# A change to a kernel

A Trainium2 kernel in raw Bass. Each change is traced through the code before it is run; then its result is given, and at the end why.

## The inputs

From the reference program:

~~~python
kernel_name = 'mk_seq_postln_d1_jaxref_r8_2f11e6'
_drawn_inputs = setup_inputs
def setup_inputs(seed: int=0):
    np.random.seed(seed)
    _w = jnp.asarray
    def _L0_attn_setup():
        import jax, jax.numpy as jnp
        import numpy as np
        EMBED = 128
        WIN = 128
        NUM_HEADS = 16
        HQ = 16
        HKV = 4
        HEAD_DIM = EMBED // NUM_HEADS
        G = HQ // HKV
        key = jax.random.key(seed)
        k = jax.random.split(key, 5)
        B, S = (1, 256)
        x = jax.random.normal(k[0], (B, S, EMBED), dtype=jnp.float32)
        Wq = jax.random.normal(k[1], (HQ * HEAD_DIM, EMBED), dtype=jnp.float32) * 0.02
        Wk = jax.random.normal(k[2], (HKV * HEAD_DIM, EMBED), dtype=jnp.float32) * 0.02
        Wv = jax.random.normal(k[3], (HKV * HEAD_DIM, EMBED), dtype=jnp.float32) * 0.02
        Wo = jax.random.normal(k[4], (EMBED, HQ * HEAD_DIM), dtype=jnp.float32) * 0.02
        return {'x': x, 'Wq': Wq, 'Wk': Wk, 'Wv': Wv, 'Wo': Wo}
    _L0_attn_in = _L0_attn_setup()
    def _L0_ffn_setup():
        import jax, jax.numpy as jnp
        import numpy as np
        TOP_K = 2
        key = jax.random.key(seed)
        ks = jax.random.split(key, 5)
        B, T, D, E, F = (2, 256, 128, 8, 256)
        scale_d = 1.0 / np.sqrt(D)
        scale_f = 1.0 / np.sqrt(F)
        return {'x': jax.random.normal(ks[0], (B, T, D), jnp.float32), 'kernel_router_DE': jax.random.normal(ks[1], (D, E), jnp.float32) * scale_d, 'kernel_gating_EDF': jax.random.normal(ks[2], (E, D, F), jnp.float32) * scale_d, 'kernel_up_EDF': jax.random.normal(ks[3], (E, D, F), jnp.float32) * scale_d, 'kernel_down_EFD': jax.random.normal(ks[4], (E, F, D), jnp.float32) * scale_f}
    _L0_ffn_in = _L0_ffn_setup()
    _d = {'L0_attn_x': _L0_attn_in['x'], 'L0_attn_Wq': _L0_attn_in['Wq'], 'L0_attn_Wk': _L0_attn_in['Wk'], 'L0_attn_Wv': _L0_attn_in['Wv'], 'L0_attn_Wo': _L0_attn_in['Wo'], 'L0_ffn_kernel_router_DE': _L0_ffn_in['kernel_router_DE'], 'L0_ffn_kernel_gating_EDF': _L0_ffn_in['kernel_gating_EDF'], 'L0_ffn_kernel_up_EDF': _L0_ffn_in['kernel_up_EDF'], 'L0_ffn_kernel_down_EFD': _L0_ffn_in['kernel_down_EFD']}
    _x0 = _d['L0_attn_x']
    _d['L0_attn_x'] = jax.random.normal(jax.random.fold_in(jax.random.key(seed), 1), (2, 2048, 128), dtype=_x0.dtype)
    del _x0
    return _d
def setup_inputs(seed=0):
    import zlib
    import numpy as np
    out = dict(_drawn_inputs(seed))
    spreads = {}
    factors = {'L0_attn_Wq': 8.0, 'L0_attn_Wk': 8.0, 'L0_attn_Wv': 2.886}
    for name, (base, spread) in spreads.items():
        noise = np.random.default_rng([zlib.crc32(name.encode()), seed]).standard_normal(out[name].shape)
        drawn = base * np.exp(spread * noise) if base else spread * noise
        out[name] = jnp.asarray(drawn.astype(out[name].dtype))
    for name, factor in factors.items():
        out[name] = (out[name] * factor).astype(out[name].dtype)
    return out
~~~

## The kernel

This version passes the check below. Parts that the changes do not touch are left out, as marked.

~~~python
from contextlib import ExitStack
import numpy as np
import concourse.bass as bass
from concourse import mybir
F32 = mybir.dt.float32
F32R = mybir.dt.float32r
BF16 = mybir.dt.bfloat16
I32 = mybir.dt.int32
ALU = mybir.AluOpType
ACT = mybir.ActivationFunctionType
AX = mybir.AxisListType
P = 128
D = 128
SEQ = 2048
NB = 2
TOK = NB * SEQ
NT = TOK // P
TPS = SEQ // P
KV, G, HD = 4, 4, 8
NR, NV = 2, 2
GT = 4 * P
NGR = TOK // GT
TC = G * P
E, F = 8, 256
FH = F // P
NH = E * FH
SCALE = 1.0 / float(np.sqrt(np.float32(HD)))
BIG = 1e30
EPS = 1e-5
RSQRT_SEED = 0x5F3759DF
KA, KB = 48, 50
RING = 8
RT_OPS = 23
RT_TILES = 8
LN2_OPS = 23
C_ID = 0
C_REV = C_ID + P
C_ADD = C_REV + E
C_DREP = C_ADD + 32
C_SEL = C_DREP + 32
C_VSEL = C_SEL + 2
C_BLK = C_VSEL + 2
C_ROW = C_BLK + 16
C_LO = C_ROW + 2
C_F32_END = C_LO + 2
C_ONEQ = C_F32_END
C_AL = C_ONEQ + P
C_AR = C_AL + 32
C_ONEK = C_AR + 32
C_BL = C_ONEK + P
C_BR = C_BL + 64
C_END = C_BR + 64
M_ONEQ, M_AL, M_AR, M_ONEK, M_BL, M_BR, M_END = (c - C_ONEQ for c in (C_ONEQ, C_AL, C_AR, C_ONEK, C_BL, C_BR, C_END))
FIRST = -2
def first_of_batch(t):
    return t % TPS == 0
def last_of_batch(t):
    return t % TPS == TPS - 1
def a_items(t):
    return [0, 1, 2, 3] + ([] if last_of_batch(t) else [4])
def b_items(t):
    return [i for i in range(5) if not (i == 0 and first_of_batch(t)) and not (i == 3 and last_of_batch(t))]
ITEMS = []
for s_ in range(FIRST, NT):
# ... lines 65 to 68 left out
AT = {it: n for n, it in enumerate(ITEMS)}
COUNT = {}
# ... lines 71 to 73 left out
N_A = sum(it[0] == "A" for it in ITEMS)
N_B = len(ITEMS) - N_A
def b_done(t):
    return COUNT["B", t, b_items(t)[-1]]
def rounds(t):
    full = [i for i in b_items(t) if i < 4]
    halves = ([] if first_of_batch(t) else [(4, 0)]) + ([] if last_of_batch(t) else [(4, 1)])
    pieces = [(i, None) for i in full] + halves
    if len(full) == 3:
        pieces = [(full[0], None), (full[1], None), (full[2], None), halves[0]]
    return [pieces[n:n + 2] for n in range(0, len(pieces), 2)]
ROUND_AT = {}
for t_ in range(NT):
    for n_ in range(len(rounds(t_))):
        ROUND_AT[t_, n_] = len(ROUND_AT) + 1
ITEM_ROUND = {}
for t_ in range(NT):
    for n_, pieces_ in enumerate(rounds(t_)):
        for i_, half_ in pieces_:
            ITEM_ROUND[t_, i_] = max(ITEM_ROUND.get((t_, i_), 0), ROUND_AT[t_, n_])
B_LIST = [it for it in ITEMS if it[0] == "B"]
def ln_group(s):
    m = (s - 5) // 4
    return m if (s - 5) % 4 == 0 and 0 <= m < NGR else None
def x_tile(s):
    t = s - 6
    return t if 0 <= t < NT else None
def lg_group(s):
    m = (s - 10) // 4
    return m if (s - 10) % 4 == 0 and 0 <= m < NGR else None
def rt_batch(s):
    m = (s - 15) // 8
    return m if (s - 15) % 8 in (0, 1) and 0 <= m < NT // RT_TILES else None
def projected(s):
    for n in range(1, NGR):
        for what, at in (("q", max(4 * n - 7, FIRST)), ("k", 4 * n - 5), ("v", 4 * n - 4)):
            if s == at:
                return n, what
    return None
TAIL_END = NT + 9
SMALL, STEP_OF = {}, {}
for s_ in range(FIRST, TAIL_END):
    if 0 <= s_ + 1 < NT:
        SMALL["nm", s_ + 1] = len(SMALL) + 1
    if x_tile(s_) is not None:
        SMALL["x1T", x_tile(s_)] = len(SMALL) + 1
    if projected(s_) is not None:
        SMALL[projected(s_)[::-1]] = len(SMALL) + 1
    if lg_group(s_) is not None:
        SMALL["lg", lg_group(s_)] = len(SMALL) + 1
    for key_ in SMALL:
        STEP_OF.setdefault(key_, s_)
def k_ready(n):
    return 5 * n + 4
def attention_moe(nc, x, xT, wq, wk, wv, wo, wr, wg, wu, wd, consts, out, q_scr):
    with ExitStack() as ctx:
        def sb(name, shape, dt=F32):
            return ctx.enter_context(nc.sbuf_tensor(name, shape, dt))
        def sem(name):
            return ctx.enter_context(nc.semaphore(name))
        cst = sb("cst", [P, C_F32_END])
        mraw = sb("mraw", [P, M_END])
        ident = cst[:, C_ID:C_ID + P]
# ... lines 137 to 141 left out
        wo_sb = sb("wo_sb", [P, D])
# ... lines 143 to 151 left out
        kt = sb("kt", [P, GT])
        q = sb("q", [P, 2, 4, TC], F32R)
        kx = sb("kx", [P, SEQ // 32, NV, 32], F32R)
        vx = sb("vx", [P, SEQ // 64, NR, 32])
        probs = sb("probs", [P, RING, NR, GT])
        mp = sb("mp", [P, 2, 2, NR, 4, NV])
        nmz = sb("nmz", [P, 2, P], F32R)
        stage = sb("stage", [4 * KV, 2, P], F32R)
        po = sb("po", [P, GT])
        rden = sb("rden", [P, P])
        attT = sb("attT", [P, P])
        st6 = sb("st6", [P, 4, 6])
        mv = sb("mv", [P, 2, 4, 2])
        nw = sb("nw", [P, 2, 3, 4])
        x1T = sb("x1T", [P, TOK])
        lgs = sb("lgs", [P, NT, E])
        rt = sb("rt", [P, 8, RT_TILES, E])
        rs = sb("rs", [P, 11, RT_TILES])
        wt = sb("wt", [P, NT, E])
        xh = sb("xh", [P, 2, GT], F32R)
# ... lines 172 to 180 left out
        pX = [ctx.enter_context(nc.psum_tensor(f"pX{i}", [P, 2, 512], F32)) for i in range(3)]
        pV = ctx.enter_context(nc.psum_tensor("pV", [P, 512], F32))
        pM = ctx.enter_context(nc.psum_tensor("pM", [P, 512], F32))
# ... lines 184 to 189 left out
        s_z = sem("s_z")
# ... lines 191 to 196 left out
        m_psum = sem("m_psum")
        m_evac = sem("m_evac")
# ... lines 199 to 208 left out
        nm_in = sem("nm_in")
# ... lines 210 to 212 left out
        oT_done = sem("oT_done")
        nd_psum = sem("nd_psum")
        den_done = sem("den_done")
        att_done = sem("att_done")
        y_psum = sem("y_psum")
        z_done = sem("z_done")
        st_done = sem("st_done")
        mv_done = sem("mv_done")
# ... lines 221 to 234 left out
        s_out = sem("s_out")
        def wait(eng, s, n):
            if n > 0:
                eng.wait_ge(s, n)
        def pair(item):
            return pX[AT[item] % 3]
        def wait_pair(eng, item):
            n = AT[item] - 3
            if n >= 0:
                old = ITEMS[n]
                eng.wait_ge(a_max if old[0] == "A" else exp_done, COUNT[old])
        def tile(t):
            return z[:, t, :]
        NORMS = 12
        MOE_STEPS = {max(2 * i - 1, 0): NT + i for i in range(TAIL_END - NT)}
        block = ctx.enter_context(nc.Block())
        @block.sync
        def _(sp):
            xg = xT.rearrange("d (n t) -> d n t", t=2 * GT)
            sp.dma_start(xt[:, 0, :], xg[:, 0, :]).then_inc(xt_in, 16)
            sp.dma_start(wq_sb[:], wq).then_inc(s_wq, 16)
            sp.dma_start(wk_sb[:], wk).then_inc(s_wk, 16)
            sp.dma_start(cst[:], consts[:, 0:C_F32_END]).then_inc(s_cst, 16)
            sp.dma_start(wv_sb[:], wv).then_inc(s_wv, 16)
            sp.wait_ge(xt_in, 16)
            sp.dma_start(xt[:, 1, :], xg[:, 1, :]).then_inc(xt_in, 16)
            def queries_out(n):
                scr = q_scr[n % 2]
                wait(sp, q_in, 96 * n)
                for j, src in enumerate((qh, ql)):
                    sp.wait_ge(q_split, 2 * n + j + 1)
                    for g in range(G):
                        sp.dma_start(scr[j].rearrange("a p c g t -> (a p) c g t")[:, :, g, :],
                                     src[32 * g:32 * g + 32, :].bitcast(F32).rearrange("p (c t) -> p c t", t=32)
                                     ).then_inc(q_out, 16)
            def queries_in(n):
                scr = q_scr[n % 2]
                sp.wait_ge(q_out, 128 * (n + 1))
                if n >= 2:
                    sp.wait_ge(b_psum, b_done(4 * (n - 2) + 3))
                for j, part in enumerate((0, 1, 0)):
                    for pr in range(NR):
                        row = 64 * pr + 16 * j
                        sp.dma_start(q[row:row + 16, n % 2].bitcast(F32).rearrange("p s c -> p (s c)"),
                                     scr[part, pr].rearrange("p c g t -> p (c g t)")).then_inc(q_in, 16)
            def step(s):
                if 0 <= s + 1 < NT:
                    a = s + 1
                    sp.wait_ge(m_evac, SMALL["nm", a])
                    wait(sp, nm_in, 64 * a)
                    for v in range(KV):
                        row = 64 * (v // 2) + KA + v % 2
                        sp.dma_start(
                            q[row:row + 1, (a // 4) % 2, a % 4, :].bitcast(F32).rearrange("o (c t) -> o c t", c=4),
                            stage[4 * v:4 * v + 4, a % 2, :].bitcast(F32)).then_inc(nm_in, 16)
                for n in range(1, NGR):
                    if s == max(4 * n - 6, FIRST):
                        queries_out(n)
                    if s == (-1 if n == 1 else 4 * n - 4):
                        queries_in(n)
                    if s == 4 * n - 4 and n + 1 < NGR:
                        sp.wait_ge(m_evac, SMALL["v", n])
                        sp.wait_ge(xt_in, 16 * (n + 1))
                        sp.dma_start(xt[:, (n + 1) % 2, :], xg[:, n + 1, :]).then_inc(xt_in, 16)
                if s == FIRST:
                    sp.dma_start(wo_sb[:], wo).then_inc(s_wts, 16)
                    sp.dma_start(wr_sb[:], wr).then_inc(s_wts, 16)
                    sp.dma_start(z[:], x.rearrange("(t p) d -> p t d", p=P)).then_inc(s_z, 16)
                    sp.dma_start(wd_sb[:], wd).then_inc(s_wd, 16)
                if 2 <= s < 10 and s % 2 == 0:
                    c = (s - 2) // 2
                    wait(sp, s_split, 2 * c)
                    sp.dma_start(raw[:], (wg, wu)[c // 2][:, (c % 2) * 1024:(c % 2 + 1) * 1024]).then_inc(s_raw, 16)
            queries_out(0)
# ... lines 309 to 312 left out
            for b in range(NGR):
                sp.wait_ge(ln2_ops, b * LN2_OPS + LN2_OPS)
                sp.dma_start(out.rearrange("(t p) d -> p t d", p=P)[:, b * 4:b * 4 + 4, :],
                             z[:, b * 4:b * 4 + 4, :]).then_inc(s_out, 16)
            sp.wait_ge(s_out, 16 * NGR)
        @block.gpsimd
        def _(pool):
            pool.memset(nmz[:].bitcast(F32), 0.0).then_inc(s_zero, 1)
            pool.memset(vx[:], 0.0).then_inc(s_zero, 1)
            def spread_keys(n, v):
                c0 = (16 * n) % (SEQ // 32)
                return pool.tensor_scalar(kx[:, c0:c0 + 16, v, :], kh[:].bitcast(F32).rearrange("p (c k) -> p c k", k=32),
                                          cst[:, C_ROW + v:C_ROW + v + 1], cst[:, C_SEL + v:C_SEL + v + 1],
                                          ALU.mult, ALU.add)
            def spread_values(n):
                if n >= 4:
                    t = min(4 * (n - 4) + 4, TPS - 1)
                    pool.wait_ge(pv_done, ROUND_AT[t, len(rounds(t)) - 1])
                c0 = (8 * n) % (SEQ // 64)
                pool.tensor_tensor(
                    vx[:, c0:c0 + 8, :, 0:16], vs[:].rearrange("p c (a e) -> p c a e", a=NR),
                    cst[:, C_BLK:C_BLK + 16].rearrange("p (c a e) -> p c a e", c=1, a=1).broadcast_to([P, 8, NR, 16]),
                    ALU.mult).then_inc(v_done, 1)
            def project(n, what):
                if what == "k":
                    done = k_ready(n - 1)
                    pool.wait_ge(m_evac, SMALL["k", n])
                    pool.wait_ge(k_ops, done)
                    pool.tensor_copy(kh[:], ks[:]).then_inc(k_ops, 1)
                    pool.wait_ge(k_ops, done + 1)
                    pool.tensor_scalar(kt[:], kh[:].bitcast(F32), cst[:, C_LO:C_LO + 1], None, ALU.mult).then_inc(k_ops, 1)
                    pool.wait_ge(k_ops, done + 2)
                    pool.tensor_tensor(kh[:], ks[:], kt[:], ALU.subtract).then_inc(k_ops, 1)
                    pool.wait_ge(k_ops, done + 3)
                    if n >= 4:
                        pool.wait_ge(b_psum, b_done(min(4 * (n - 4) + 4, TPS - 1)))
                    for v in range(NV):
                        spread_keys(n, v).then_inc(k_ops, 1)
                if what == "q":
                    pool.wait_ge(m_evac, SMALL["q", n])
                    pool.wait_ge(q_out, 128 * n)
                    pool.tensor_copy(qh[:], qs[:]).then_inc(q_split, 1)
                    pool.wait_ge(q_split, 2 * n + 1)
                    pool.tensor_tensor(ql[:], qs[:], qh[:].bitcast(F32), ALU.subtract).then_inc(q_split, 1)
                if what == "v":
                    pool.wait_ge(m_evac, SMALL["v", n])
                    spread_values(n)
# ... lines 360 to 382 left out
            def split_weights(c):
                hi, lo = ((gh, gl), (uh, ul))[c // 2]
                cols = slice((c % 2) * 1024, (c % 2 + 1) * 1024)
                pool.wait_ge(s_raw, 16 * c + 16)
                pool.tensor_copy(hi[:, cols], raw[:]).then_inc(s_split, 1)
                pool.wait_ge(s_split, 2 * c + 1)
                pool.tensor_tensor(lo[:, cols], raw[:], hi[:, cols].bitcast(F32), ALU.subtract).then_inc(s_split, 1)
            def split_tokens(b):
                pool.wait_ge(m_evac, SMALL["x1T", 4 * b + 3])
                if b >= 2:
                    pool.wait_ge(u_psum, (b - 1) * NH)
                cols = x1T[:, b * GT:(b + 1) * GT]
                pool.tensor_copy(xh[:, b % 2, :], cols).then_inc(xh_done, 1)
                pool.wait_ge(xh_done, b + 1)
                pool.tensor_tensor(xl[:, b % 2, :], cols, xh[:, b % 2, :].bitcast(F32),
                                   ALU.subtract).then_inc(xl_done, 1)
            def step(s):
                if projected(s) is not None:
                    project(*projected(s))
                if ln_group(s) is not None:
                    norm(ln_group(s))
                if 3 <= s < 11 and s % 2 == 1:
                    split_weights((s - 3) // 2)
                if s in (20, 21):
                    split_tokens(s - 20)
# ... lines 408 to 412 left out
        def _(pe):
            def q_cols(t, rows, pr, a, b):
                return q[64 * pr:64 * pr + rows, (t // 4) % 2, t % 4, a * P:b * P]
            def k_cols(rows, pr, a, b):
                return kx[64 * pr:64 * pr + rows, a:b].rearrange("p c v k -> p (c v k)")
            def mask_rows(pr, a, b):
                return mask[64 * pr:64 * pr + 64, a:b]
            def scores_a(t, i):
# ... lines 421 to 439 left out
                else:
# ... lines 441 to 445 left out
                    for pr in range(NR):
                        mm = pe.matmul(bank[:, pr, 0:256].rearrange("p (a k) -> p a k", k=32),
                                       mask_rows(pr, M_ONEQ, M_ONEQ + P),
                                       mask_rows(pr, M_AR, M_AR + 32).rearrange("p (o k) -> p o k", o=1).broadcast_to([64, 8, 32]),
                                       start=False, stop=True, skip_group_check=True)
                mm.then_inc(a_psum, 1)
            def scores_b(t, i):
                item = ("B", t, i)
# ... lines 454 to 457 left out
                wait_pair(pe, item)
                def triangle(pr, a, b, cols):
                    return pe.matmul(bank[:, pr, a * P:b * P].rearrange("p (c g t) -> p c g t", g=G, t=32),
                                     mask_rows(pr, M_ONEK, M_ONEK + P),
                                     mask_rows(pr, cols, cols + 32 * (b - a)).rearrange(
                                         "p (c o t) -> p c o t", o=1, t=32).broadcast_to([64, b - a, G, 32]),
                                     start=False, stop=True, skip_group_check=True)
# ... lines 465 to 475 left out
                else:
# ... lines 477 to 482 left out
                    for pr in range(NR):
                        mm = triangle(pr, 0 if left else 2, 4 if right else 2, M_BL if left else M_BR)
                mm.then_inc(b_psum, 1)
            def values(t, n):
                first = [True, True]
                if n == 0:
                    wait(pe, att_done, t)
                    need = t if last_of_batch(t) else t + 1
                    pe.wait_ge(v_done, need // 4 + 1)
                pieces = rounds(t)[n]
                pe.wait_ge(exp_done, max(COUNT["B", t, i] for i, half in pieces))
                c = 2 * (t % TPS)
                for part, (i, half) in enumerate(pieces):
                    if half is None:
                        chunk, cols = c + i - 1, slice(0, TC)
                    else:
                        chunk, cols = (c - 2, c + 3)[half], slice(256 * half, 256 * half + 256)
                    src = probs[:, (COUNT["B", t, i] - 1) % RING]
                    for pr in range(NR):
                        row = 32 * (2 * part + pr)
                        mm = pe.matmul(pV[row:row + 32, cols], vx[:, chunk, pr, :], src[:, pr, cols],
                                       start=n == 0, stop=True, skip_group_check=True)
                mm.then_inc(pv_done, 1)
            def maxima(a):
                pe.wait_ge(nm_done, a + 1)
                return pe.matmul(pM[:, 0:P], nmz[:, a % 2, :], identr[:], start=True, stop=True,
                                 skip_group_check=True)
            def sums(t):
                pe.wait_ge(oT_done, t + 1)
                for at, cols in ((0, C_ADD), (P, C_DREP)):
                    for g in range(G):
                        mm = pe.matmul(pV[32 * g:32 * g + 32, at:at + P], cst[:, cols:cols + 32],
                                       po[:].rearrange("p (c g t) -> p c g t", c=4, g=G)[:, :, g, :], start=at == 0, stop=True, skip_group_check=True)
                mm.then_inc(nd_psum, 1)
            def output(t):
                pe.wait_ge(att_done, t + 1)
                pe.matmul(pM[:, 256:384], attT[:], wo_sb[:], start=True, stop=True,
                          skip_group_check=True).then_inc(y_psum, 1)
            def turn(t):
                pe.wait_ge(x1_done, t + 1)
                return pe.transpose(pM[:, P:2 * P], tile(t), ident)
            def logits(m):
                pe.wait_ge(m_evac, SMALL["x1T", 4 * m + 3])
                for t in range(4 * m, 4 * m + 4):
                    mm = pe.matmul(pM[:, (t % 4) * E:(t % 4 + 1) * E], x1T[:, t * P:(t + 1) * P], wr_sb[:],
                                   start=t % 4 == 0, stop=True, skip_group_check=True)
                mm.then_inc(m_psum, 1)
            def tokens(n):
                return xt[:, n % 2, :].rearrange("p (c o k) -> p c o k", o=2, k=32)[:, :, 0, :]
            def values_of(bank, n):
                for c in range(8):
                    mm = pe.matmul(bank[:, c * 32:(c + 1) * 32], xt[:, n % 2, c * P:(c + 1) * P], wv_sb[:],
                                   start=c == 0, stop=True, skip_group_check=True)
                return mm
            def project(n, what):
                pe.wait_ge(xt_in, 16 * (n + 1))
                if what == "k":
                    mm = pe.matmul(pM[:], wk_sb[:], tokens(n), start=True, stop=True, skip_group_check=True)
                elif what == "q":
                    mm = pe.matmul(pM[:], wq_sb[:], tokens(n), start=True, stop=True, skip_group_check=True)
                else:
                    mm = values_of(pM, n)
                mm.then_inc(m_psum, 1)
            def a_item(t, i):
                if 0 <= t < NT and i in a_items(t):
                    scores_a(t, i)
            def b_item(t, i):
                if 0 <= t < NT and i in b_items(t):
                    scores_b(t, i)
            def has(t):
                return 0 <= t < NT
            def step(s):
                if s == FIRST:
                    pe.wait_ge(s_const, 4)
                if s == 1:
                    pe.wait_ge(s_wts, 32)
                a_item(s + 2, 0)
                b_item(s, 0)
                if has(s - 1):
                    for n in range(1, len(rounds(s - 1))):
                        values(s - 1, n)
                if has(s + 1) or x_tile(s) is not None:
                    wait(pe, z_done, min(s - 1, NT))
                    at = SMALL["nm", s + 1] if has(s + 1) else SMALL["x1T", x_tile(s)]
                    wait(pe, m_evac, at - 1)
                if has(s + 1):
                    mm = maxima(s + 1)
                if x_tile(s) is not None:
                    mm = turn(x_tile(s))
                if has(s + 1) or x_tile(s) is not None:
                    mm.then_inc(m_psum, int(has(s + 1)) + int(x_tile(s) is not None))
                a_item(s + 2, 1)
                b_item(s, 1)
                a_item(s + 2, 2)
                if has(s - 1):
                    sums(s - 1)
                if projected(s) is not None:
                    wait(pe, m_evac, SMALL[projected(s)[::-1]] - 1)
                    project(*projected(s))
                if lg_group(s) is not None:
                    pe.wait_ge(m_evac, SMALL["lg", lg_group(s)] - 1)
                    logits(lg_group(s))
                b_item(s, 2)
                a_item(s + 2, 3)
                b_item(s, 3)
                if has(s - 1):
                    wait(pe, m_evac, max((SMALL[key] for key in SMALL if STEP_OF[key] <= s), default=0))
                    output(s - 1)
                if has(s):
                    values(s, 0)
                a_item(s + 2, 4)
                b_item(s, 4)
            pe.wait_ge(xt_in, 16)
            pe.wait_ge(s_wq, 16)
            pe.matmul(pX[0][:, 0, :], wq_sb[:], tokens(0), start=True, stop=True, skip_group_check=True).then_inc(p0_psum, 1)
            pe.wait_ge(s_wk, 16)
            pe.matmul(pX[0][:, 1, :], wk_sb[:], tokens(0), start=True, stop=True, skip_group_check=True).then_inc(p0_psum, 1)
            pe.wait_ge(s_wv, 16)
            values_of(pX[1][:, 0, :], 0).then_inc(p0_psum, 1)
            pe.wait_ge(k_ops, k_ready(0))
# ... lines 603 to 610 left out
            def gate_up(b, n):
                cols = slice(n * P, (n + 1) * P)
                def product(bank, hi, lo):
                    pe.matmul(bank, hi[:, cols], xh[:, b % 2, :], start=True, stop=False)
                    pe.matmul(bank, hi[:, cols], xl[:, b % 2, :], start=False, stop=False)
                    return pe.matmul(bank, lo[:, cols], xh[:, b % 2, :], start=False, stop=True)
                wait(pe, sg_done, b * NH + n - 1)
                wait(pe, h_done, b * NH + n - 1)
                product(pX[0][:, n % 2, :], gh, gl).then_inc(g_psum, 1)
                product(pX[1][:, n % 2, :], uh, ul).then_inc(u_psum, 1)
            def down(b, e):
                bank = pX[2][:, e % 2, :]
                wait(pe, h_done, b * NH + FH * e + FH)
                wait(pe, acc_done, b * E + e - 1)
                for t in range(4):
                    for f in range(FH):
                        n = FH * e + f
                        mm = pe.matmul(bank[:, t * P:(t + 1) * P], hid[:, n % 4, t * P:(t + 1) * P],
                                       wd_sb[:, n, :], start=f == 0, stop=f == FH - 1, skip_group_check=True)
                mm.then_inc(d_psum, 1)
            for b in range(NGR):
                pe.wait_ge(xl_done, b + 1)
# ... lines 633 to 642 left out
        def _(act):
# ... lines 644 to 651 left out
            act.activation(kx[:, 0:16, 0, :], kh[:].bitcast(F32).rearrange("p (c k) -> p c k", k=32), ACT.Identity,
                           bias=cst[:, C_SEL:C_SEL + 1], scale=cst[:, C_ROW:C_ROW + 1]).then_inc(k_ops, 1)
            act.copy(identr[:], ident).then_inc(s_const, 1)
            act.wait_ge(s_zero, 2)
            for v in range(NV):
                act.activation(vx[:, :, :, 16 + v], ident[:, 0:64].rearrange("p (c r) -> p c r", r=NR), ACT.Identity,
                               bias=cst[:, C_VSEL + v:C_VSEL + v + 1], scale=0.0).then_inc(s_const, 1)
            act.wait_ge(s_mask, 16)
            act.copy(mask[:], mraw[:]).then_inc(s_const, 1)
            def project(n, what):
                act.wait_ge(m_psum, SMALL[what, n])
                if what == "k":
                    act.wait_ge(k_ops, k_ready(n - 1))
                    act.activation(ks[:], pM[:], ACT.Copy).then_inc(m_evac, 1)
                elif what == "q":
                    act.wait_ge(q_split, 2 * n)
                    act.activation(qs[:], pM[:], ACT.Copy, scale=SCALE).then_inc(m_evac, 1)
                else:
                    act.wait_ge(v_done, n)
                    act.activation(vs[:].rearrange("p c e -> p (c e)"), pM[:, 0:256], ACT.Copy).then_inc(m_evac, 1)
            def exps(t, i):
                if not (0 <= t < NT and i in b_items(t)):
                    return
                item = ("B", t, i)
                n = COUNT[item]
                act.wait_ge(b_psum, n)
                if n > RING:
                    old = B_LIST[n - 1 - RING]
                    act.wait_ge(pv_done, ITEM_ROUND[old[1], old[2]])
                dst = probs[:, (n - 1) % RING]
                src = pair(item)
                if i == 4 and (first_of_batch(t) or last_of_batch(t)):
                    cols = slice(256, 512) if first_of_batch(t) else slice(0, 256)
                    act.activation(dst[:, :, cols], src[:, :, cols], ACT.Exp).then_inc(exp_done, 1)
                else:
                    act.activation(dst, src[:], ACT.Exp).then_inc(exp_done, 1)
            def step(s):
                exps(s, 0)
                if 0 <= s - 1 < NT:
                    act.wait_ge(pv_done, ROUND_AT[s - 1, len(rounds(s - 1)) - 1])
                    wait(act, nd_psum, s - 1)
                    act.copy(po[:], pV[:]).then_inc(oT_done, 1)
                if 0 <= s + 1 < NT:
                    a = s + 1
                    act.wait_ge(m_psum, SMALL["x1T", x_tile(s)] if x_tile(s) is not None else SMALL["nm", a])
                    wait(act, nm_in, 64 * (a - 1))
                    act.activation(stage[:, a % 2, :], pM[0:4 * KV, 0:P], ACT.Copy).then_inc(m_evac, 1)
                t = x_tile(s)
                if t is not None:
                    act.wait_ge(m_psum, SMALL["x1T", t])
                    act.copy(x1T[:, t * P:(t + 1) * P], pM[:, P:2 * P]).then_inc(m_evac, 1)
                exps(s, 1)
                if projected(s) is not None:
                    project(*projected(s))
                m = lg_group(s)
                if m is not None:
                    act.wait_ge(m_psum, SMALL["lg", m])
                    act.copy(lgs[:, 4 * m:4 * m + 4, :], pM[:, 0:4 * E].rearrange("p (t e) -> p t e", e=E)).then_inc(m_evac, 1)
                exps(s, 2)
                exps(s, 3)
                if rt_batch(s) is not None:
                    m = rt_batch(s)
                    if (s - 15) % 8 == 0:
                        act.wait_ge(rt_ops, m * RT_OPS + 2)
                        act.activation(rt[:, 1], rt[:, 0], ACT.Exp).then_inc(rt_exp, 1)
                    else:
                        act.wait_ge(rt_ops, m * RT_OPS + 17)
                        act.activation(rs[:, 7, :], rs[:, 6, :], ACT.Exp).then_inc(rt_exp, 1)
                exps(s, 4)
            for s in range(FIRST, NT):
                step(s)
            act.wait_ge(pv_done, ROUND_AT[NT - 1, 0])
            for b in range(NGR):
                for n in range(NH):
                    if b == 0 and n in MOE_STEPS:
                        step(MOE_STEPS[n])
                    if b == 0 and n == 0:
                        act.wait_ge(pv_done, len(ROUND_AT))
                    act.wait_ge(g_psum, b * NH + n + 1)
                    wait(act, h_done, b * NH + n - 1)
                    act.activation(sg[:, n % 2, :], pX[0][:, n % 2, :], ACT.Silu).then_inc(sg_done, 1)
        @block.vector
        def _(dve):
# ... lines 735 to 748 left out
            def each(v):
                return v.rearrange("p (t o) -> p t o", o=1).broadcast_to([P, RT_TILES, E])
            def rt_op(m, n):
                lg = lgs[:, m * RT_TILES:(m + 1) * RT_TILES, :]
                ls, ex, pr, eq, key, one1, one2, p2 = (rt[:, i] for i in range(8))
                mx, sm, ri, m1, km, m2, dm, e2, den, w1, w2 = (rs[:, i, :] for i in range(11))
                rev = cst[:, C_REV:C_REV + E].rearrange("p (o e) -> p o e", o=1).broadcast_to([P, RT_TILES, E])
                if n == 0:
                    dve.wait_ge(m_evac, SMALL["lg", 2 * m + 1])
                if n == 2:
                    dve.wait_ge(rt_exp, m * 2 + 1)
                if n == 17:
                    dve.wait_ge(rt_exp, m * 2 + 2)
                wait(dve, rt_ops, m * RT_OPS + n)
                def largest(dst, src):
                    return dve.tensor_reduce(dst, src, AX.X, ALU.max)
# ... lines 765 to 811 left out
            def largest_score(t, i):
                if not (0 <= t < NT and i in a_items(t)):
                    return
                item = ("A", t, i)
                src = pair(item)
                dve.wait_ge(a_psum, COUNT[item])
                if i == 0:
                    wait(dve, nm_done, t - 1)
                if i < 4:
                    c = 4 * (t % TPS)
                    n = (min(c + i + 4, SEQ // 32) - max(c + i - 4, 0)) * 32
                    dve.tensor_reduce(mp[:, t % 2, 0, :, i, :],
                                      src[:, :, 0:2 * n].rearrange("p r (c v k) -> p r v c k", v=NV, k=32),
                                      AX.XY, ALU.max).then_inc(a_max, 1)
                else:
                    dve.tensor_reduce(mp[:, t % 2, 1].rearrange("p r c v -> p r (c v)"),
                                      src[:, :, 0:256].rearrange("p r (a k) -> p r a k", k=32),
                                      AX.X, ALU.max).then_inc(a_max, 1)
            def negated(t):
                parts = 1 if last_of_batch(t) else 2
                dve.wait_ge(a_max, COUNT["A", t, a_items(t)[-1]])
                if t >= 2:
                    dve.wait_ge(m_psum, SMALL["nm", t - 2])
                dve.tensor_reduce(nmz[:, t % 2, 0:4 * KV].rearrange("p (r v c) -> p r c v", r=NR, v=NV),
                                  mp[:, t % 2, 0:parts].rearrange("p n r c v -> p r c v n"),
                                  AX.X, ALU.max, negate=True).then_inc(nm_done, 1)
            def step(s):
                t, a = s - 1, s + 2
                m, half = rt_batch(s), (s - 15) % 8
                largest_score(a, 0)
                if 0 <= t - 1 < NT:
                    dve.wait_ge(st_done, t)
                    dve.bn_aggr(mv[:, ((t - 1) // 4) % 2, (t - 1) % 4, :], st6[:, (t - 1) % 4, :]).then_inc(mv_done, 1)
                largest_score(a, 1)
                g = ln_group(s)
                if g is not None:
                    y = nw[:, g % 2, 1, :]
                    dve.wait_ge(mv_done, 4 * g + 4)
                    if g >= 2:
                        dve.wait_ge(x1_done, 4 * (g - 1))
                    dve.tensor_scalar(nw[:, g % 2, 0, :], mv[:, g % 2, :, 1], EPS, None, ALU.add).then_inc(ln_seed, 1)
                    dve.wait_ge(ln_seed, 2 * g + 1)
                    dve.tensor_scalar(y.bitcast(I32), nw[:, g % 2, 0, :].bitcast(I32), -0.5, float(RSQRT_SEED),
                                      ALU.mult, ALU.add).then_inc(ln_seed, 1)
                if m is not None and half == 0:
                    for n in range(0, 2):
                        rt_op(m, n)
                largest_score(a, 2)
                if 0 <= t < NT:
                    dve.wait_ge(nd_psum, t + 1)
                    wait(dve, att_done, t)
                    dve.reciprocal(rden[:], pV[:, P:2 * P]).then_inc(den_done, 1)
                    dve.wait_ge(den_done, t + 1)
                    wait(dve, y_psum, t)
                    dve.tensor_tensor(attT[:], pV[:, 0:P], rden[:], ALU.mult).then_inc(att_done, 1)
                if m is not None and half == 1:
                    for n in range(17, RT_OPS):
                        rt_op(m, n)
                largest_score(a, 3)
                largest_score(a, 4)
                if 0 <= a < NT:
                    negated(a)
                if 0 <= t < NT:
                    if t == 0:
                        dve.wait_ge(s_z, 16)
                    dve.wait_ge(y_psum, t + 1)
                    dve.tensor_tensor(tile(t), pM[:, 256:384], tile(t), ALU.add).then_inc(z_done, 1)
                if m is not None and half == 0:
                    for n in range(2, 9):
                        rt_op(m, n)
                if 0 <= t < NT:
                    if t >= 4:
                        dve.wait_ge(mv_done, t - 3)
                    dve.wait_ge(z_done, t + 1)
                    dve.bn_stats(st6[:, t % 4, :], tile(t)).then_inc(st_done, 1)
                if m is not None and half == 0:
                    for n in range(9, 17):
                        rt_op(m, n)
            dve.wait_ge(q_split, 1)
            dve.scalar_tensor_tensor(ql[:], pX[0][:, 0, :], SCALE, qh[:].bitcast(F32), ALU.mult,
                                     ALU.subtract).then_inc(q_split, 1)
            dve.wait_ge(k_ops, 1)
            dve.wait_ge(s_cst, 16)
            dve.scalar_tensor_tensor(kh[:], kh[:].bitcast(F32), cst[:, C_LO + 1:C_LO + 2], pX[0][:, 1, :], ALU.mult,
                                     ALU.add).then_inc(k_ops, 1)
            for s in range(FIRST, NT):
                step(s)
            def hidden(b, n):
                dve.wait_ge(sg_done, b * NH + n + 1)
                dve.wait_ge(u_psum, b * NH + n + 1)
                wait(dve, d_psum, b * E + (n - 4) // 2 + 1)
                dve.tensor_tensor(hid[:, n % 4, :], sg[:, n % 2, :], pX[1][:, n % 2, :], ALU.mult).then_inc(h_done, 1)
            def accumulate(b, e):
                bank = pX[2][:, e % 2, :]
                dve.wait_ge(d_psum, b * E + e + 1)
                wait(dve, acc_done, b * E + e)
                if e == 0 and b % 2 == 0:
                    dve.wait_ge(rt_ops, (b // 2 + 1) * RT_OPS)
                for t in range(4):
                    op = dve.scalar_tensor_tensor(tile(b * 4 + t), bank[:, t * P:(t + 1) * P],
                                                  wt[:, b * 4 + t, e:e + 1], tile(b * 4 + t), ALU.mult, ALU.add)
                op.then_inc(acc_done, 1)
            def ln2_op(b, n):
                if n >= 8:
                    wait(dve, ln2_ops, b * LN2_OPS + n)
                if n < 4:
                    dve.bn_stats(st6[:, n, :], tile(b * 4 + n)).then_inc(ln2_ops, 1)
                elif n < 8:
                    dve.bn_aggr(mv[:, 0, n - 4, :], st6[:, n - 4, :]).then_inc(ln2_ops, 1)
                elif n < 19:
                    rsqrt_op(n - 8, mv[:, 0, :, 1])
                else:
                    i = n - 19
                    dve.tensor_scalar(tile(b * 4 + i), tile(b * 4 + i), mv[:, 0, i, 0:1], nw[:, 0, 1, i:i + 1],
                                      ALU.subtract, ALU.mult).then_inc(ln2_ops, 1)
            for b in range(NGR):
                for n in range(NH):
# ... lines 929 to 947 left out
            for n in range(LN2_OPS):
                if n == 0:
                    dve.wait_ge(acc_done, NGR * E)
                if n == 4:
                    dve.wait_ge(ln2_ops, (NGR - 1) * LN2_OPS + 4)
                ln2_op(NGR - 1, n)
def constants():
    cst = np.zeros((P, C_END), np.float32)
    cst[:, C_ID:C_ID + P] = np.eye(P)
    cst[:, C_REV:C_REV + E] = np.arange(E, 0, -1)
    for part in range(2):
        for pr in range(NR):
            base = 32 * (2 * part + pr)
            for v in range(NV):
                for e in range(HD):
                    cst[base + HD * v + e, C_ADD + (2 * pr + v) * HD + e] = 1.0
                    cst[base + 16 + v, C_DREP + (2 * pr + v) * HD + e] = 1.0
    for pr in range(NR):
        for v in range(NV):
            cst[64 * pr + KA + v, C_SEL + v] = 1.0
    for v in range(NV):
        cst[:, C_VSEL + v] = np.arange(P) // 32 % 2 == v
        cst[:, C_BLK + HD * v:C_BLK + HD * v + HD] = cst[:, C_VSEL + v:C_VSEL + v + 1]
    row = np.arange(P) % 64
    for v in range(NV):
        cst[:, C_ROW + v] = (row < KA) & (row // HD % 2 == v)
# ... lines 974 to 976 left out
    for pr in range(NR):
# ... lines 978 to 985 left out
def kernel(L0_attn_x, L0_attn_Wq, L0_attn_Wk, L0_attn_Wv, L0_attn_Wo, L0_ffn_kernel_router_DE,
# ... lines 987 to 1011 left out
    ins = [nc.dram_tensor(n, a.shape, mybir.dt.from_np(a.dtype), kind="ExternalInput").ap() for n, a in arrays.items()]
    out = nc.dram_tensor("out", (TOK, D), F32, kind="ExternalOutput").ap()
    q_scr = nc.dram_tensor("q_scr", (2, 2, NR, 16, GT // 32, G, 32), F32, kind="Internal").ap()
# ... lines 1015 to 1018 left out
~~~

## The check

Each version is built for the chip and then run in the instruction-level simulator with its race detector on. The run must end, and the outputs must be finite and agree with the reference within bounds. A version can fail by a data race, a semaphore race, a deadlock, NaN or inf, wrong values, a read of memory that it has not written, or a refusal by the build. The simulator fills memory that was never written with NaN and refuses most reads of bytes that still belong to an earlier tile.

## Change 1, to the kernel above

~~~diff
--- before.py
+++ after.py
@@ -36,8 +36,8 @@
 C_ID = 0
 C_REV = C_ID + P
 C_ADD = C_REV + E
-C_DREP = C_ADD + 32
-C_SEL = C_DREP + 32
+C_DEN = C_ADD + 32
+C_SEL = C_DEN + KV
 C_VSEL = C_SEL + 2
 C_BLK = C_VSEL + 2
 C_ROW = C_BLK + 16
@@ -93,24 +93,24 @@
             ITEM_ROUND[t_, i_] = max(ITEM_ROUND.get((t_, i_), 0), ROUND_AT[t_, n_])
 B_LIST = [it for it in ITEMS if it[0] == "B"]
 def ln_group(s):
-    m = (s - 5) // 4
-    return m if (s - 5) % 4 == 0 and 0 <= m < NGR else None
+    m = (s - 6) // 4
+    return m if (s - 6) % 4 == 0 and 0 <= m < NGR else None
 def x_tile(s):
-    t = s - 6
+    t = s - 7
     return t if 0 <= t < NT else None
 def lg_group(s):
-    m = (s - 10) // 4
-    return m if (s - 10) % 4 == 0 and 0 <= m < NGR else None
+    m = (s - 11) // 4
+    return m if (s - 11) % 4 == 0 and 0 <= m < NGR else None
 def rt_batch(s):
-    m = (s - 15) // 8
-    return m if (s - 15) % 8 in (0, 1) and 0 <= m < NT // RT_TILES else None
+    m = (s - 16) // 8
+    return m if (s - 16) % 8 in (0, 1) and 0 <= m < NT // RT_TILES else None
 def projected(s):
     for n in range(1, NGR):
         for what, at in (("q", max(4 * n - 7, FIRST)), ("k", 4 * n - 5), ("v", 4 * n - 4)):
             if s == at:
                 return n, what
     return None
-TAIL_END = NT + 9
+TAIL_END = NT + 10
 SMALL, STEP_OF = {}, {}
 for s_ in range(FIRST, TAIL_END):
     if 0 <= s_ + 1 < NT:
@@ -121,6 +121,8 @@
         SMALL[projected(s_)[::-1]] = len(SMALL) + 1
     if lg_group(s_) is not None:
         SMALL["lg", lg_group(s_)] = len(SMALL) + 1
+    if 0 <= s_ - 1 < NT:
+        SMALL["att", s_ - 1] = len(SMALL) + 1
     for key_ in SMALL:
         STEP_OF.setdefault(key_, s_)
 def k_ready(n):
@@ -158,8 +160,9 @@
         nmz = sb("nmz", [P, 2, P], F32R)
         stage = sb("stage", [4 * KV, 2, P], F32R)
         po = sb("po", [P, GT])
-        rden = sb("rden", [P, P])
-        attT = sb("attT", [P, P])
+        rden = sb("rden", [P, G * KV])
+        att = sb("att", [P, P])
+        attT = sb("attT", [P, 2, P])
         st6 = sb("st6", [P, 4, 6])
         mv = sb("mv", [P, 2, 4, 2])
         nw = sb("nw", [P, 2, 3, 4])
@@ -509,15 +512,16 @@
                                  skip_group_check=True)
             def sums(t):
                 pe.wait_ge(oT_done, t + 1)
-                for at, cols in ((0, C_ADD), (P, C_DREP)):
-                    for g in range(G):
-                        mm = pe.matmul(pV[32 * g:32 * g + 32, at:at + P], cst[:, cols:cols + 32],
-                                       po[:].rearrange("p (c g t) -> p c g t", c=4, g=G)[:, :, g, :], start=at == 0, stop=True, skip_group_check=True)
+                for g in range(G):
+                    mm = pe.matmul(pV[:, 36 * g:36 * g + 36], po[:, g * P:(g + 1) * P], cst[:, C_ADD:C_ADD + 36],
+                                   start=g == 0, stop=True, skip_group_check=True)
                 mm.then_inc(nd_psum, 1)
+            def turn_heads(t):
+                pe.wait_ge(att_done, t + 1)
+                pe.transpose(pM[:, 384:512], att[:], ident).then_inc(m_psum, 1)
             def output(t):
-                pe.wait_ge(att_done, t + 1)
-                pe.matmul(pM[:, 256:384], attT[:], wo_sb[:], start=True, stop=True,
-                          skip_group_check=True).then_inc(y_psum, 1)
+                return pe.matmul(pM[:, 256:384], attT[:, t % 2, :], wo_sb[:], start=True, stop=True,
+                                 skip_group_check=True)
             def turn(t):
                 pe.wait_ge(x1_done, t + 1)
                 return pe.transpose(pM[:, P:2 * P], tile(t), ident)
@@ -561,10 +565,11 @@
                 if has(s - 1):
                     for n in range(1, len(rounds(s - 1))):
                         values(s - 1, n)
-                if has(s + 1) or x_tile(s) is not None:
-                    wait(pe, z_done, min(s - 1, NT))
-                    at = SMALL["nm", s + 1] if has(s + 1) else SMALL["x1T", x_tile(s)]
-                    wait(pe, m_evac, at - 1)
+                if has(s + 1) or has(s - 2) or x_tile(s) is not None:
+                    wait(pe, m_evac, max((SMALL[key] for key in SMALL if STEP_OF[key] < s), default=0))
+                if has(s - 2):
+                    wait(pe, z_done, s - 2)
+                    output(s - 2).then_inc(y_psum, 1)
                 if has(s + 1):
                     mm = maxima(s + 1)
                 if x_tile(s) is not None:
@@ -577,20 +582,23 @@
                 if has(s - 1):
                     sums(s - 1)
                 if projected(s) is not None:
+                    wait(pe, z_done, s - 1)
                     wait(pe, m_evac, SMALL[projected(s)[::-1]] - 1)
                     project(*projected(s))
                 if lg_group(s) is not None:
+                    pe.wait_ge(z_done, min(s - 1, NT))
                     pe.wait_ge(m_evac, SMALL["lg", lg_group(s)] - 1)
                     logits(lg_group(s))
                 b_item(s, 2)
                 a_item(s + 2, 3)
                 b_item(s, 3)
+                a_item(s + 2, 4)
                 if has(s - 1):
-                    wait(pe, m_evac, max((SMALL[key] for key in SMALL if STEP_OF[key] <= s), default=0))
-                    output(s - 1)
+                    wait(pe, z_done, s - 1)
+                    wait(pe, m_evac, SMALL["att", s - 1] - 1)
+                    turn_heads(s - 1)
                 if has(s):
                     values(s, 0)
-                a_item(s + 2, 4)
                 b_item(s, 4)
             pe.wait_ge(xt_in, 16)
             pe.wait_ge(s_wq, 16)
@@ -690,7 +698,8 @@
                 if 0 <= s - 1 < NT:
                     act.wait_ge(pv_done, ROUND_AT[s - 1, len(rounds(s - 1)) - 1])
                     wait(act, nd_psum, s - 1)
-                    act.copy(po[:], pV[:]).then_inc(oT_done, 1)
+                    act.copy(po[:].rearrange("p (g c t) -> p c g t", g=G, c=4),
+                             pV[:].rearrange("p (c g t) -> p c g t", g=G, c=4)).then_inc(oT_done, 1)
                 if 0 <= s + 1 < NT:
                     a = s + 1
                     act.wait_ge(m_psum, SMALL["x1T", x_tile(s)] if x_tile(s) is not None else SMALL["nm", a])
@@ -711,12 +720,16 @@
                 exps(s, 3)
                 if rt_batch(s) is not None:
                     m = rt_batch(s)
-                    if (s - 15) % 8 == 0:
+                    if (s - 16) % 8 == 0:
                         act.wait_ge(rt_ops, m * RT_OPS + 2)
                         act.activation(rt[:, 1], rt[:, 0], ACT.Exp).then_inc(rt_exp, 1)
                     else:
                         act.wait_ge(rt_ops, m * RT_OPS + 17)
                         act.activation(rs[:, 7, :], rs[:, 6, :], ACT.Exp).then_inc(rt_exp, 1)
+                if 0 <= s - 1 < NT:
+                    act.wait_ge(m_psum, SMALL["att", s - 1])
+                    wait(act, y_psum, s - 2)
+                    act.copy(attT[:, (s - 1) % 2, :], pM[:, 384:512]).then_inc(m_evac, 1)
                 exps(s, 4)
             for s in range(FIRST, NT):
                 step(s)
@@ -835,14 +848,26 @@
                 dve.tensor_reduce(nmz[:, t % 2, 0:4 * KV].rearrange("p (r v c) -> p r c v", r=NR, v=NV),
                                   mp[:, t % 2, 0:parts].rearrange("p n r c v -> p r c v n"),
                                   AX.X, ALU.max, negate=True).then_inc(nm_done, 1)
+            def residual(t):
+                if 0 <= t < NT:
+                    if t == 0:
+                        dve.wait_ge(s_z, 16)
+                    dve.wait_ge(y_psum, t + 1)
+                    dve.tensor_tensor(tile(t), pM[:, 256:384], tile(t), ALU.add).then_inc(z_done, 1)
+                    if t >= 4:
+                        dve.wait_ge(mv_done, t - 3)
+                    dve.wait_ge(z_done, t + 1)
+                    dve.bn_stats(st6[:, t % 4, :], tile(t)).then_inc(st_done, 1)
+            def aggregate(t):
+                if 0 <= t < NT:
+                    dve.wait_ge(st_done, t + 1)
+                    dve.bn_aggr(mv[:, (t // 4) % 2, t % 4, :], st6[:, t % 4, :]).then_inc(mv_done, 1)
             def step(s):
                 t, a = s - 1, s + 2
-                m, half = rt_batch(s), (s - 15) % 8
+                m, half = rt_batch(s), (s - 16) % 8
                 largest_score(a, 0)
-                if 0 <= t - 1 < NT:
-                    dve.wait_ge(st_done, t)
-                    dve.bn_aggr(mv[:, ((t - 1) // 4) % 2, (t - 1) % 4, :], st6[:, (t - 1) % 4, :]).then_inc(mv_done, 1)
                 largest_score(a, 1)
+                residual(t - 1)
                 g = ln_group(s)
                 if g is not None:
                     y = nw[:, g % 2, 1, :]
@@ -857,13 +882,18 @@
                     for n in range(0, 2):
                         rt_op(m, n)
                 largest_score(a, 2)
+                aggregate(t - 1)
                 if 0 <= t < NT:
                     dve.wait_ge(nd_psum, t + 1)
                     wait(dve, att_done, t)
-                    dve.reciprocal(rden[:], pV[:, P:2 * P]).then_inc(den_done, 1)
+                    nd = pV[:, 0:4 * 36].rearrange("p (g e) -> p g e", g=G)
+                    dve.reciprocal(rden[:].rearrange("p (g v) -> p g v", g=G), nd[:, :, 32:36]).then_inc(den_done, 1)
                     dve.wait_ge(den_done, t + 1)
-                    wait(dve, y_psum, t)
-                    dve.tensor_tensor(attT[:], pV[:, 0:P], rden[:], ALU.mult).then_inc(att_done, 1)
+                    wait(dve, m_psum, SMALL["att", t - 1] if t else 0)
+                    dve.tensor_tensor(att[:].rearrange("p (g v e) -> p g v e", g=G, v=KV),
+                                      nd[:, :, 0:32].rearrange("p g (v e) -> p g v e", v=KV),
+                                      rden[:].rearrange("p (g v o) -> p g v o", g=G, v=KV).broadcast_to([P, G, KV, HD]),
+                                      ALU.mult).then_inc(att_done, 1)
                 if m is not None and half == 1:
                     for n in range(17, RT_OPS):
                         rt_op(m, n)
@@ -871,21 +901,8 @@
                 largest_score(a, 4)
                 if 0 <= a < NT:
                     negated(a)
-                if 0 <= t < NT:
-                    if t == 0:
-                        dve.wait_ge(s_z, 16)
-                    dve.wait_ge(y_psum, t + 1)
-                    dve.tensor_tensor(tile(t), pM[:, 256:384], tile(t), ALU.add).then_inc(z_done, 1)
                 if m is not None and half == 0:
-                    for n in range(2, 9):
-                        rt_op(m, n)
-                if 0 <= t < NT:
-                    if t >= 4:
-                        dve.wait_ge(mv_done, t - 3)
-                    dve.wait_ge(z_done, t + 1)
-                    dve.bn_stats(st6[:, t % 4, :], tile(t)).then_inc(st_done, 1)
-                if m is not None and half == 0:
-                    for n in range(9, 17):
+                    for n in range(2, 17):
                         rt_op(m, n)
             dve.wait_ge(q_split, 1)
             dve.scalar_tensor_tensor(ql[:], pX[0][:, 0, :], SCALE, qh[:].bitcast(F32), ALU.mult,
@@ -961,7 +978,7 @@
             for v in range(NV):
                 for e in range(HD):
                     cst[base + HD * v + e, C_ADD + (2 * pr + v) * HD + e] = 1.0
-                    cst[base + 16 + v, C_DREP + (2 * pr + v) * HD + e] = 1.0
+                cst[base + 16 + v, C_DEN + 2 * pr + v] = 1.0
     for pr in range(NR):
         for v in range(NV):
             cst[64 * pr + KA + v, C_SEL + v] = 1.0
~~~

### Trace

1. The hunks in diff order.
 - Constants: `C_DREP` (32 columns) becomes `C_DEN` (4 columns), and later offsets move.
 - `ln_group`, `x_tile`, `lg_group` and `rt_batch` each move one step later; `TAIL_END` goes from NT+9 to NT+10.
 - `SMALL` gains `("att", s-1)` as the last key of each step.
 - Buffers: `rden` is [P,16], `att` is new, `attT` has two slots.
 - PE: `sums` writes pV columns 0:144; `turn_heads` writes pM 384:512 and counts `m_psum`; `output` moves to the next step; pM waits change; `a_item(s+2, 4)` moves up.
 - ACT: `po` is written in (g c t) order; the rt test uses 16; an `attT` copy counts `m_evac`.
 - DVE: `residual` and `aggregate` for tile s-2; a new division into `att`; rt ops 2 to 16 run together.
 - `constants`: the denominator column is set once per v.

2. Is the new sum right? pV columns are (c g t). The copy to `po` views both sides as p c g t, so `po[:, g*P:(g+1)*P]` holds the 128 tokens of one g. As the stationary operand it gives [128 tokens, 36]: columns 0:32 are numerators (2pr+v)*8+e, and 32:36 are denominators 2pr+v. C_DEN = C_ADD+32, so `C_ADD:C_ADD+36` covers both. `start=g == 0` clears the bank's bits over all four quadrants, and g=1..3 overwrite clear bits on disjoint columns, as the Trainium skill's PSUM page allows. No accumulation is lost.

3. Division: `nd[:, :, 32:36]` is [P,4,4], matching `rden`. The multiply has one PSUM tensor input and one SBUF input. `att` columns are 32g+8v+e, and the transpose puts that on partitions, the row order the former `attT` had. `att` is reused after `m_psum` reaches `SMALL["att", t-1]`, which is when `turn_heads(t-1)` has completed. pV is next overwritten by `values(s, 0)`, behind `att_done` s. The values come out as before.

4. Do the `m_psum` and `m_evac` counts match? The PE order in a step is nm and x1T (one combined increment), projection, lg, att. The ACT order is stage, x1T, projection, lg, att. `SMALL` has the same order. `attT[:, (s-1) % 2]` is rewritten after `wait(act, y_psum, s - 2)`, that is after `output(s-3)`, the previous user of that slot. Both sequences agree.

5. Could the middle steps lock? Take s=10. PE: `output(8)` needs `m_evac` up to att(8), copied by ACT in step 9. `turn_heads(9)` needs `att_done` 10 and `z_done` 9. DVE step 10 runs `residual(8)` after `largest_score(12, 1)`, whose scores PE issues before `sums(9)`; then it divides tile 9. ACT copies att(9) before `exps(10, 4)`, and PE issues `b_item(10, 4)` after the transpose. No cycle shows there; the bodies of scores_a and scores_b are partly left out.

6. Layer norm: group g is seeded at step 4g+6; tile 4g+3 is aggregated at step 4g+5, so `mv_done` 4g+4 is reached. Tile 4g+8 overwrites slot 0 of the same mv half at step 4g+10. Its residual waits on `y_psum` from `output(4g+8)`, issued after `turn(4g)` in step 4g+7 had waited on `x1_done` 4g+1. norm itself is left out.

7. PSUM bank pM: does DVE's `residual` read columns 256:384 while PE goes on to `maxima` and `turn` in the same bank? For s up to 29, `largest_score(s+2, 1)` precedes `residual(s-2)` in DVE and waits on `a_psum` from `a_item(s+2, 1)`, which PE issues after maxima and turn. Matmuls complete in program order, so that PE write is over. From s=30 on, a=32 is past NT and that wait disappears: at s=30, `output(28)` raises `y_psum`, then `maxima(31)` and `turn(23)` write pM with no `z_done` wait between, while `residual(28)` may read. The columns are disjoint, but the Trainium skill's PSUM page says a collision goes by bank and quadrant. ACT's stage copy against the DVE read is likewise not ordered by a printed line. This stands as a possible bank conflict that depends on timing.

8. The tail: which steps must run? With NT=32, `x_tile` ends at s=38, and lg group 7 is at s=11+28=39. `rt_batch` for m=3 gives s=16+24=40 (half 0) and s=41 (half 1): (41-16)//8=3 and 25%8=1. TAIL_END=42, so step 41 is inside the intended range.

9. Is step 41 called? `MOE_STEPS = {max(2 * i - 1, 0): NT + i for i in range(TAIL_END - NT)}` now has i=0..9. Its keys are 0,1,3,5,7,9,11,13,15,17, and key 17 maps to step 41. ACT's tail reads `for n in range(NH): if b == 0 and n in MOE_STEPS: step(MOE_STEPS[n])`. NH = E*FH = 8*2 = 16, so n stops at 15. Key 15 is i=8, step 40. Step 41 is never issued on ACT. Before the change i stopped at 8 and the last half, at s=15+24+1=40, was exactly key 15.

10. What is lost? Step 41's ACT branch is `act.wait_ge(rt_ops, m * RT_OPS + 17)` and `act.activation(rs[:, 7, :], rs[:, 6, :], ACT.Exp).then_inc(rt_exp, 1)`. In ACT's step each batch gives two `rt_exp` increments, so `rt_exp` stops at 7 instead of 8. In `rt_op`, `if n == 17: dve.wait_ge(rt_exp, m * 2 + 2)` asks for 8 when m=3.

11. Can hidden lines on DVE avoid this? Lines 929 to 947, DVE's tail, are left out. If DVE runs step 41, it stops at `rt_exp` 8. If it skips step 41 as ACT does, the printed step issues rt_op 17..22 for batch 3 nowhere else, and `accumulate(6, 0)` waits `rt_ops` (6//2+1)*23 = 92, which is not reached. ACT's tail is fully printed and issues no other routing exponential. Either route leaves DVE waiting for ever, then PE on `h_done`, and SP on `ln2_ops`.

12. Space and operands: rden shrinks from 512 to 64 bytes per partition, while `att` and the second `attT` slot add 1024. Growth is small. The fp32 transpose uses fp32 `ident` and an fp32 PSUM output.

13. Ranking: the missing step 41 is certain on every schedule. The bank overlap of step 7 comes earlier in the run but needs actual or reported same-bank concurrency on disjoint columns. The forecast is a hang on the last routing batch, with a bank conflict around steps 30 to 33 as the runner-up.

Verdict before the run: it deadlocks (chance of passing: 3 in 100).

### Result

The version failed with a data race.

~~~text
PsumBankConflict: PSUM bank conflict (core 0): DVE READ(pM) and the earlier Activation READ(pM) both use PSUM bank 7, partitions 0-31, and nothing orders them: the earlier instruction is Activation instruction #29 and engine DVE is only synchronized with Activation instructions through #26.
Prior Instruction I-5589 : ACT Activation wait:S[nm_in]>=128 out=[dt.float32r@stage_set+128:[[256, 16], [1, 128]]] in=[dt.float32@pM_set:[[512, 16], [1, 128]], 0, 1, 0] func=ActivationFunctionType.Copy  update:S[m_evac]++1
Current Instruction I-6893 : DVE TensorTensor wait:S[y_psum]>=1 out=[dt.float32@z_set:[[4096, 128], [1, 128]]] in=[dt.float32@pM_set+256:[[512, 128], [1, 128]], dt.float32@z_set:[[4096, 128], [1, 128]]] op=AluOpType.add  update:S[z_done]++1
~~~

## Trying a fix

Step 7 found it: I-5589 is ACT's stage copy for a=3 (`nm_in` 128), I-6893 is `residual(0)` (`y_psum` 1), both in step 2. DVE must wait on `m_evac` there. `turn(27)` lacks `z_done` 32 likewise; step 9's lost step 41 needs a key below 16.

~~~diff
--- before.py
+++ after.py
@@ -250,5 +250,5 @@
             return z[:, t, :]
         NORMS = 12
-        MOE_STEPS = {max(2 * i - 1, 0): NT + i for i in range(TAIL_END - NT)}
+        MOE_STEPS = {max(2 * i - 3, i): NT + i for i in range(TAIL_END - NT)}
         block = ctx.enter_context(nc.Block())
         @block.sync
@@ -567,7 +567,7 @@
                         values(s - 1, n)
                 if has(s + 1) or has(s - 2) or x_tile(s) is not None:
+                    wait(pe, z_done, min(s - 2, NT))
                     wait(pe, m_evac, max((SMALL[key] for key in SMALL if STEP_OF[key] < s), default=0))
                 if has(s - 2):
-                    wait(pe, z_done, s - 2)
                     output(s - 2).then_inc(y_psum, 1)
                 if has(s + 1):
@@ -854,4 +854,6 @@
                         dve.wait_ge(s_z, 16)
                     dve.wait_ge(y_psum, t + 1)
+                    turned = x_tile(t + 2)
+                    dve.wait_ge(m_evac, SMALL["nm", t + 3] if turned is None else SMALL["x1T", turned])
                     dve.tensor_tensor(tile(t), pM[:, 256:384], tile(t), ALU.add).then_inc(z_done, 1)
                     if t >= 4:
~~~

The `m_evac` count proves that this step's stage and x1T copies, and the PE writes before them, are over. Later pM writers wait on `z_done`. ACT reaches those copies without this DVE step, so no cycle appears. The keys become 0, 1, 2, 3, 5 up to 15 and cover step 41. The main risk is the left-out tail loops, which likely use `MOE_STEPS` and now run a step at n=2, or a second unordered access there. Chance of passing: 80 in 100.

The patched version passed the check.

The run confirms the patch as a whole, not on a chip; no hunk was tested alone, so neither step 34's gap nor the hang is shown by a run. The patch cures the fault: the `m_evac` wait orders both reads, and the new keys reach step 41. It gives up the overlap of `residual` with that step's stage and x1T copies. Another place to mend is PE: `output(s - 2)` could follow `maxima`, `turn` and their evacuation. The left-out tail loops were guessed at, and marked likely.

## Why change 1 failed

The rule that decides is the Trainium skill's PSUM page: different engines must be kept apart per bank and quadrant, even read against read on disjoint columns. Before the change, PE waited on every evacuation with `STEP_OF[key] <= s` before `output(s - 1)`, so `y_psum` implied that the stage copy was over. The moved `output` waits only for `STEP_OF[key] < s`.

On a chip, overlapping reads raise `PSUM_COLLISION` and mostly return wrong data; whether these overlap in time was not run.

The trace in hindsight. Steps 7 and 13 went wrong. Step 7 tested PE's writes against the residual read and placed the danger "From s=30 on". It named the failing pair, "ACT's stage copy against the DVE read is likewise not ordered by a printed line", yet never followed it back to step 2. `largest_score(s+2, 1)` orders PE's `maxima`, not ACT's later copy.

Step 13 then called the conflict a matter of timing. The detector reports missing order, so the pair fails at the first residual, long before the MoE tail. Comparing the removed `<= s` wait with the new `< s` wait would have shown this.

The hang of steps 9 to 11 is sound on the printed ACT lines: key 17 is outside n = 0..15, so `rt_exp` stops at 7. It was not run. The patched version lacks it: its `MOE_STEPS` puts i=9 at key 15. Step 7 also missed `turn(27)` at step 34, where `has(32)` is false and no printed wait covered `residual(31)`.

To carry over. When a PSUM consumer moves to another step and its producer's evacuation wait shrinks from this step's keys to earlier ones, pair every engine's access to that bank in the first such step, reads against reads included. With a detector that objects to missing order, rank an unordered pair by where it is first met, not by how likely the overlap is.
